# A change to a kernel

A Trainium2 kernel in raw Bass. Each change is traced through the code before it is run; then its result is given, and at the end why.

## The inputs

From the reference program:

~~~python
kernel_name = 'mk_perceiver_d2_seqx_r2_81bd69'
~~~

The reference program's inputs, by name, type and shape:

~~~text
x: float32 [4, 128, 512]
ctx_1024: float32 [4, 2048, 512]
mask_BxS2_bk0: bool [4, 2048]
L0_xattn_Wq: float32 [512, 512]
L0_xattn_bq: float32 [512]
L0_xattn_Wk: float32 [512, 512]
L0_xattn_bk: float32 [512]
L0_xattn_Wv: float32 [512, 512]
L0_xattn_bv: float32 [512]
L0_xattn_Wo: float32 [512, 512]
L0_xattn_bo: float32 [512]
L0_attn_mask: bool [1024, 1024]
L0_attn_Wq: float32 [512, 512]
L0_attn_bq: float32 [512]
L0_attn_Wk: float32 [512, 512]
L0_attn_bk: float32 [512]
L0_attn_Wv: float32 [512, 512]
L0_attn_bv: float32 [512]
L0_attn_Wo: float32 [512, 512]
L0_attn_bo: float32 [512]
L0_ffn_clip_x: float32 [1]
L0_ffn_clip_down: float32 [1]
L0_ffn_w_gate: float32 [1408, 512]
L0_ffn_w_up: float32 [1408, 512]
L0_ffn_w_down: float32 [512, 1408]
L1_xattn_ln_x_g: float32 [512]
L1_xattn_ln_x_b: float32 [512]
L1_xattn_ln_l_g: float32 [512]
L1_xattn_ln_l_b: float32 [512]
L1_xattn_Wq: float32 [512, 1024]
L1_xattn_Wkv: float32 [512, 2048]
L1_xattn_Wout: float32 [1024, 512]
L1_xattn_ln_o_g: float32 [512]
L1_xattn_ln_o_b: float32 [512]
L1_attn_W_qkv: float32 [1536, 512]
L1_attn_b_qkv: float32 [1536]
L1_ffn_w1: float32 [512, 2048]
L1_ffn_b1: float32 [2048]
L1_ffn_w2: float32 [2048, 512]
L1_ffn_b2: float32 [512]
~~~

## The kernel

This version passes the check below. Parts that the changes do not touch are left out, as marked.

~~~python
from contextlib import ExitStack
import concourse.bass as bass
from concourse import mybir
P = 128
B = 4
D = 512
KT = D // P
SKV = 2048
CH = 512
NCH = B * SKV // CH
H = 16
F0 = 1408
FT0 = F0 // P
F1 = 2048
FT1 = F1 // P
BANK = 512
EPS = 1e-5
X_SCALE = 16.0
W_SCALE = 64.0
UNSCALE = 1.0 / (X_SCALE * W_SCALE)
# ... lines 21 to 25 left out
F16 = mybir.dt.float16
# ... lines 27 to 31 left out
def first(c):
# ... lines 33 to 42 left out
    def sb(self, name, shape, dt=F32):
        return self.ctx.enter_context(self.nc.sbuf_tensor(f"{self.prefix}_{name}", shape, dt))
    def sem(self, name):
        SPENT.append(self.nc.alloc_semaphore(f"{self.prefix}_{name}"))
        return SPENT[-1]
SPENT = []
def clear_semaphores(nc):
# ... lines 50 to 56 stand in the diff
        veps, std, rstd = m.sb("veps", [P, B]), m.sb("std", [P, B]), m.sb("rstd", [P, B])
        stats_done, moments_done, var_done = m.sem("stats_done"), m.sem("moments_done"), m.sem("var_done")
        std_done, rstd_done, z_done = m.sem("std_done"), m.sem("rstd_done"), m.sem("z_done")
        turned, copied_a, copied_v = m.sem("turned"), m.sem("copied_a"), m.sem("copied_v")
        with nc.Block() as block:
            @block.sync
            def _(sp):
                load(sp, loads)
            if clear is not None:
                @block.gpsimd
                def _(pool):
                    clear(pool)
            @block.vector
            def _(dve):
                for b in range(B):
                    nc.vector.bn_stats(stats[:, b, :], src[:, b, :]).then_inc(stats_done, 1)
# ... lines 73 to 76 left out
                if twice:
# ... lines 78 to 82 left out
                nc.vector.reciprocal(rstd[:], std[:]).then_inc(rstd_done, 1)
                dve.wait_ge(rstd_done, 1)
# ... lines 85 to 91 stand in the diff
                        dve.wait_ge(turned, k + 1)
                        if affine is None:
                            nc.vector.tensor_copy(zT[:, k, :], g.PS[:, k, :]).then_inc(copied_v, 1)
                        else:
                            nc.vector.tensor_scalar(zT[:, k, :], g.PS[:, k, :], affine[0][:, k:k + 1],
                                                    affine[1][:, k:k + 1], ALU.mult, ALU.add)\
                                .then_inc(copied_v, 1)
            @block.scalar
            def _(act):
                if copies is not None:
                    copies(act, 0)
                act.wait_ge(var_done, 1)
# ... lines 104 to 110 stand in the diff
                        act.wait_ge(turned, k + 1)
                        if affine is None:
                            nc.scalar.copy(zT[:, k, :], g.PS[:, k, :]).then_inc(copied_a, 1)
                        else:
                            nc.scalar.activation(zT[:, k, :], g.PS[:, k, :], ACT.Identity,
                                                 bias=affine[1][:, k:k + 1], scale=affine[0][:, k:k + 1])\
                                .then_inc(copied_a, 1)
            if turns is not None:
# ... lines 119 to 125 stand in the diff
                    idle_matmuls(nc, g, 32)
                    for b in range(B):
                        pe.wait_ge(z_done, b + 1)
                        for k in range(KT):
                            t = nc.tensor.transpose(g.PS[:, k, b * P:(b + 1) * P],
                                                    z[:, b, k * P:(k + 1) * P], g.ident[:])
                            if b == B - 1:
                                t.then_inc(turned, 1)
# ... lines 134 to 137 left out
def load(sp, loads):
    for dst, src, sem in loads:
        sp.dma_start(dst, src).then_inc(sem, 16)
def add_product(nc, g, name, a, w, bias, loaded, largest=None, shifts=None, wholes=None):
    with ExitStack() as ctx:
        m = Memory(nc, ctx, name)
        aT = m.sb("aT", [P, KT, D])
        turned, copied_a, copied_v = m.sem("turned"), m.sem("copied_a"), m.sem("copied_v")
        product, based, added = m.sem("product"), m.sem("based"), m.sem("added")
        with nc.Block() as block:
            @block.tensor
            def _(pe):
                for k in range(KT):
# ... lines 151 to 153 left out
                    t.then_inc(turned, 1)
                    idle_matmuls(nc, g, 3 if k < KT - 1 else 12)
                pe.wait_ge(loaded, 32)
                pe.wait_ge(copied_a, 2)
                pe.wait_ge(copied_v, 2)
# ... lines 159 to 164 left out
            def _(act):
                for k in (0, 2):
                    act.wait_ge(turned, k + 1)
                    nc.scalar.copy(aT[:, k, :], g.PS[:, k, :]).then_inc(copied_a, 1)
# ... lines 169 to 175 left out
            def _(dve):
                for k in (1, 3):
                    dve.wait_ge(turned, k + 1)
                    nc.vector.tensor_copy(aT[:, k, :], g.PS[:, k, :]).then_inc(copied_v, 1)
# ... lines 180 to 189 left out
def context_attention_0(nc, g, d):
    DH, HG, W = D // H, 4, 33
# ... lines 192 to 195 left out
    with ExitStack() as ctx:
# ... lines 197 to 206 left out
        with ExitStack() as sub:
# ... lines 208 to 217 left out
            zT = s.sb("zT", [P, KT, D])
# ... lines 219 to 226 left out
            w_in, w_hi_done, w_lo_done = [s.sem("w_in0"), s.sem("w_in1")], s.sem("w_hi_done"), s.sem("w_lo_done")
# ... lines 228 to 239 left out
            def clear(pool):
# ... lines 241 to 246 left out
            layer_norm(nc, g, "a0ln", g.x, z, zT, clear=clear,
                       loads=[(wq[:].rearrange("p k n -> p (k n)"), d["L0x_wqT"], loaded),
# ... lines 249 to 257 left out
            with nc.Block() as block:
# ... lines 259 to 323 left out
                def _(act):
# ... lines 325 to 330 left out
                    def value_hi(c, t):
# ... lines 332 to 334 left out
                        nc.scalar.activation(v_hi[c % 2][:, t, :, 0:DH], g.PS[:, J0 + t % 2, :], ACT.Copy,
                                             scale=UNSCALE).then_inc(v_hi_done, 1)
# ... lines 337 to 354 left out
                    for f in range(KT):
                        act.wait_ge(product, f + 1)
                        nc.scalar.activation(qf[:, f, :], g.PS[:, f, :], ACT.Identity, bias=bqs[:, f:f + 1],
                                             scale=DH ** -0.5).then_inc(q_done, 1)
# ... lines 359 to 374 left out
                def _(dve):
                    def context_lo(c, k):
                        e = c % 2
                        dve.wait_ge(c_hi_done, KT * c + k + 1)
                        nc.vector.scalar_tensor_tensor(out=c_lo[e][:, k, :], in0=cf[e][:, k * CH:(k + 1) * CH],
                                                       scalar=X_SCALE, in1=c_hi[e][:, k, :],
                                                       op0=ALU.mult, op1=ALU.subtract).then_inc(c_lo_done, 1)
                    def split_lo(c, n):
                        if n < 4:
                            dve.wait_ge(k_hi_done, 4 * c + n + 1)
                            nc.vector.scalar_tensor_tensor(out=k_lo[:, n, :], in0=g.PS[:, J0 + n % 2, :],
                                                           scalar=UNSCALE, in1=k_hi[:, n, :], op0=ALU.mult,
                                                           op1=ALU.subtract).then_inc(k_lo_done, 1)
                        else:
                            t = n - 4
                            dve.wait_ge(v_hi_done, 4 * c + t + 1)
                            nc.vector.scalar_tensor_tensor(
                                out=v_lo[c % 2][:, t, :, 0:DH],
                                in0=g.PS[:, J0 + t % 2, :].rearrange("p (h n) -> p h n", h=H), scalar=UNSCALE,
                                in1=v_hi[c % 2][:, t, :, 0:DH], op0=ALU.mult, op1=ALU.subtract).then_inc(v_lo_done, 1)
# ... lines 395 to 410 left out
                    for i, (hi, lo) in enumerate(((wk_hi, wk_lo), (wv_hi, wv_lo))):
                        dve.wait_ge(w_hi_done, i + 1)
                        nc.vector.scalar_tensor_tensor(out=lo[:], in0=w_raw[:, i, :], scalar=W_SCALE, in1=hi[:],
                                                       op0=ALU.mult, op1=ALU.subtract).then_inc(w_lo_done, 1)
# ... lines 415 to 421 left out
                    for n in range(8):
                        split_lo(0, n)
                        if n == 3:
# ... lines 425 to 427 left out
                            nc.vector.tensor_tensor(cq_lo, cq[:], cq_hi, ALU.subtract).then_inc(cq_lo_done, 1)
# ... lines 429 to 449 left out
                def _(pe):
                    def project(c, n):
# ... lines 452 to 462 left out
                        step = 0
# ... lines 464 to 514 left out
                    for n in range(8):
                        pe.wait_ge(w_lo_done, 1 if n < 4 else 2)
# ... lines 517 to 532 left out
        with ExitStack() as sub:
            s = Memory(nc, sub, "a0o")
            a = s.sb("a", [P, B, D])
            wo, bo, out_loaded = s.sb("wo", [P, KT, D]), s.sb("bo", [P, D]), s.sem("out_loaded")
# ... lines 537 to 560 left out
            add_product(nc, g, "a0p", a, wo, bo, out_loaded)
def linear_attention_0(nc, g, d, qw):
    DH, HG, W = D // H, 4, 33
    with ExitStack() as ctx:
        m = Memory(nc, ctx, "l0")
        q, k, v = m.sb("q", [P, B, KT, HG * P]), m.sb("k", [P, KT, D]), m.sb("v", [P, B, H, W])
        with ExitStack() as sub:
            s = Memory(nc, sub, "l0q")
# ... lines 569 to 575 stand in the diff
            cleared, v_done = s.sem("cleared"), s.sem("v_done")
            def weights(i, name):
                return w[:, i % 2, :, :].rearrange("p k n -> p (k n)"), d[name], w_in[i]
            layer_norm(nc, g, "l0ln", g.x, z, zT,
                       loads=[weights(0, "L0a_wqT"), (bias[:, 0, :], d["L0a_bq"], w_in[0]),
                              weights(1, "L0a_wkT"), (bias[:, 1, :], d["L0a_bk"], w_in[1]),
                              (bv[:], d["L0a_bv"].broadcast_to([P, D]), w_in[2])])
            with nc.Block() as block:
# ... lines 584 to 611 left out
                def _(act):
                    for n in range(2 * KT):
                        act.wait_ge(neg_done, n + 1)
                        nc.scalar.activation(ex[:, n, :], ex[:, n, :], ACT.Exp).then_inc(exp_done, 1)
                @block.vector
                def _(dve):
                    def both_signs(n):
# ... lines 619 to 623 left out
                        nc.vector.tensor_scalar(pos[:, n, :], g.PS[:, n, :], y_bias, 0.0, ALU.add, ALU.max).then_inc(pos_done, 1)
# ... lines 625 to 658 left out
        wo, bo, out_loaded = m.sb("wo", [P, KT, D]), m.sb("bo", [P, D]), m.sem("out_loaded")
# ... lines 660 to 743 left out
class QuantisedWeights:
# ... lines 745 to 747 left out
    def __init__(self, nc, m):
# ... lines 749 to 751 left out
        self.scale = {"w_gate": m.sb("sg", [P, FT0]), "w_up": m.sb("su", [P, FT0]), "w_down": m.sb("sd", [P, KT])}
# ... lines 753 to 759 left out
        self.turned, self.copied = m.sem("turned"), m.sem("copied")
# ... lines 761 to 784 left out
    def shift(self, act, name):
# ... lines 786 to 789 left out
        for i in range(self.TILES[name]):
            self.nc.scalar.activation(w[:, i, :], w[:, i, :], ACT.Identity, bias=self.round[:, 0:1],
                                      scale=self.inv[:, j, i:i + 1]).then_inc(self.shifted, 1)
    def whole(self, pool, name):
# ... lines 794 to 800 left out
    def turn(self, g, pe, name, i, bank):
# ... lines 802 to 804 left out
        for k in range(KT):
            src = o[:, k, i * P:(i + 1) * P] if name == "w_down" else o[:, i, k * P:(k + 1) * P]
# ... lines 807 to 816 left out
def quantised_ffn_0(nc, g, d, qw):
    with ExitStack() as ctx:
# ... lines 819 to 823 left out
        scaled, w_hi_done, w_lo_done = m.sem("scaled"), m.sem("w_hi_done"), m.sem("w_lo_done")
# ... lines 825 to 837 left out
        layer_norm(nc, g, "f0ln", g.x, z, turns=gate_turns, copies=gate_copies,
                   loads=[(clip[:, 0:1], d["clip_x"].broadcast_to([P, 1]), clip_in),
# ... lines 840 to 850 left out
        clip_exp, step, top_done, all_done = m.sem("clip_exp"), m.sem("step"), m.sem("top_done"), m.sem("all_done")
        zq_done, turned, copied_a, copied_v = m.sem("zq_done"), m.sem("turned"), m.sem("copied_a"), m.sem("copied_v")
# ... lines 853 to 856 left out
        with nc.Block() as block:
            @block.gpsimd
            def _(pool):
                nc.gpsimd.memset(ones[:], 1.0).then_inc(ones_set, 1)
                hi, lo = g.next_weights[0]
                pool.wait_ge(diag_done, KT)
                pool.wait_ge(raw_in[0], 16)
                nc.gpsimd.tensor_scalar(raw[:, 0, :], raw[:, 0, :], W_SCALE, 0.0, ALU.mult, ALU.add).then_inc(scaled, 1)
                pool.wait_ge(scaled, 1)
                nc.gpsimd.tensor_scalar(hi[:], raw[:, 0, :], 1.0, 0.0, ALU.mult, ALU.add).then_inc(w_hi_done, 1)
                pool.wait_ge(w_hi_done, 1)
                nc.gpsimd.tensor_tensor(lo[:], raw[:, 0, :], hi[:], ALU.subtract).then_inc(w_lo_done, 1)
                hi, lo = g.next_weights[1]
                pool.wait_ge(wv_hi_done, 4)
                nc.gpsimd.tensor_tensor(lo[:], raw[:, 1, :], hi[:], ALU.subtract).then_inc(w_lo_done, 1)
            @block.scalar
            def _(act):
                act.wait_ge(clip_in, 32)
                nc.scalar.activation(cexp[:], clip[:], ACT.Exp, scale=-1.0).then_inc(clip_exp, 1)
                for i in range(FT0):
                    qw.keep(g, act, "w_up", i, 4 + i % 4)
                for k in (0, 1):
                    act.wait_ge(turned, k + 1)
                    nc.scalar.copy(zqT[:, k, :], g.PS[:, k, 0:256].bitcast(BF16)).then_inc(copied_a, 1)
                act.wait_ge(scale_done, 2)
                for i in range(FT0):
# ... lines 883 to 892 left out
                    elif i < 8:
                        act.wait_ge(wv_scaled, i // 2 + 1)
                        nc.scalar.copy(g.next_weights[1][0][:, part], raw[:, 1, part]).then_inc(wv_hi_done, 1)
                for i in range(5):
                    qw.keep(g, act, "w_down", i, (0, 2)[i % 2])
                for i in range(FT0):
# ... lines 899 to 901 left out
                    nc.scalar.activation(hq[:, i, :], hT[:, i, :], ACT.Copy, bias=-ROUND).then_inc(hq_done, 1)
            @block.vector
            def _(dve):
                count = [0]
                def one(ins):
                    ins.then_inc(step, 1)
                    count[0] += 1
                    dve.wait_ge(step, count[0])
# ... lines 910 to 925 left out
                for b in range(B):
                    one(nc.vector.tensor_scalar(zt[:, b, :], z[:, b, :], inv[:, 0:1], 127.0, ALU.mult, ALU.min))
                    one(nc.vector.tensor_scalar(zt[:, b, :], zt[:, b, :], -128.0, ROUND, ALU.max, ALU.add))
                    nc.vector.tensor_scalar(zq[:, b, :], zt[:, b, :], ROUND, None, ALU.subtract).then_inc(zq_done, 1)
                for k in (2, 3):
                    dve.wait_ge(turned, k + 1)
                    nc.vector.tensor_copy(zqT[:, k, :], g.PS[:, k, 0:256].bitcast(BF16)).then_inc(copied_v, 1)
# ... lines 933 to 964 left out
            def _(pe):
# ... lines 966 to 981 left out
                for b in range(B):
                    pe.wait_ge(zq_done, b + 1)
                    for k in range(KT):
                        t = nc.tensor.transpose(g.PS[:, k, 0:256].bitcast(BF16)[:, b * P:(b + 1) * P],
                                                zq[:, b, k * P:(k + 1) * P], g.identb[:])
                        if b == B - 1:
                            t.then_inc(turned, 1)
                pe.wait_ge(copied_a, 2)
                pe.wait_ge(copied_v, 2)
# ... lines 991 to 1028 left out
def context_attention_1(nc, g, d):
    HF, DH, W = 2, 64, 65
    FT = H // HF
    NT = CH // P
# ... lines 1033 to 1045 left out
    PLACE = {use: n for n, use in enumerate(RING_ORDER)}
# ... lines 1047 to 1058 left out
    def sums_by(j, gp, side):
        return B * GQ + 4 * (j - 1) + 2 * gp + side + 1
# ... lines 1061 to 1067 stand in the diff
        q_hi, q_lo = m_.sb("q_hi", [P, B, FT, P], F16), m_.sb("q_lo", [P, B, FT, P], F16)
        top = m_.sb("top", [P, B, H])
        x_hi = [m_.sb(f"x_hi{i}", [P, KT, CH], F16) for i in range(2)]
        x_lo = [m_.sb(f"x_lo{i}", [P, KT, CH], F16) for i in range(2)]
        gx, bx, maskc = m_.sb("gx", [P, KT]), m_.sb("bx", [P, KT]), m_.sb("maskc", [P, NCH * NT])
        negones, ident2 = m_.sb("negones", [P, P], BF16), m_.sb("ident2", [P, DH], BF16)
        wk, wv = [[w[:].rearrange("p (k n) -> p k n", k=KT) for w in halves] for halves in g.next_weights]
# ... lines 1075 to 1139 left out
        def inverse_root(act, c):
# ... lines 1141 to 1143 left out
            nc.scalar.activation(y0[:], lnv[:], ACT.Exp, scale=-0.5).then_inc(y0_done, 1)
# ... lines 1145 to 1163 left out
        with ExitStack() as sub:
# ... lines 1165 to 1169 left out
            layer_norm(nc, g, "a1in", g.x, z, lT, affine=(gl, bl), ready=(affine_in, 32), twice=True,
                       loads=[(gl[:], d["L1x_gl"], affine_in), (bl[:], d["L1x_bl"], affine_in),
# ... lines 1172 to 1180 left out
            with nc.Block() as block:
# ... lines 1182 to 1185 left out
                def _(pool):
                    nc.gpsimd.tensor_scalar(x_hi[0][:], lT[:], X_SCALE, 0.0, ALU.mult, ALU.add).then_inc(x_hi_done, 1)
# ... lines 1188 to 1213 left out
                def _(dve):
# ... lines 1215 to 1217 left out
                    nc.vector.tensor_scalar(gx[:], cols[:, 0, :], X_SCALE, None, ALU.mult).then_inc(made, 1)
                    nc.vector.tensor_scalar(bx[:], cols[:, 1, :], X_SCALE, None, ALU.mult).then_inc(made, 1)
                    nc.vector.tensor_scalar(maskc[:], mask8[:], -MASKED, MASKED, ALU.mult, ALU.add).then_inc(made, 1)
                    dve.wait_ge(x_hi_done, 1)
                    nc.vector.scalar_tensor_tensor(out=x_lo[0][:].rearrange("p k n -> p (k n)"),
                                                   in0=lT[:].rearrange("p k n -> p (k n)"), scalar=X_SCALE,
                                                   in1=x_hi[0][:].rearrange("p k n -> p (k n)"), op0=ALU.mult,
                                                   op1=ALU.subtract).then_inc(x_lo_done, 1)
# ... lines 1226 to 1230 left out
                    for f in range(FT):
# ... lines 1232 to 1234 left out
                        nc.vector.tensor_tensor(q_lo[:, :, f, :], qf[:, f, :].rearrange("p (b n) -> p b n", b=B),
                                                q_hi[:, :, f, :], ALU.subtract).then_inc(lo_done, 1)
                        if 3 <= f < 3 + KT:
                            context_lo(dve, 0, f - 3)
        def mm_keys(out, e, f):
            step = 0
# ... lines 1241 to 1246 left out
        def mm_values(out, e, t, group):
            step = 0
# ... lines 1249 to 1255 left out
        with ExitStack() as sub:
# ... lines 1257 to 1288 left out
            with nc.Block() as block:
# ... lines 1290 to 1353 left out
                def _(act):
                    def evacuate(j, v):
                        e, n = j % 2, v // 2
                        if v % 2 == 0:
# ... lines 1358 to 1360 left out
                            nc.scalar.activation(k_hi[e][:, n, :], g.PS[:, ring_bank("keys", j, n), :], ACT.Copy,
                                                 scale=UNSCALE).then_inc(k_hi_done, 1)
# ... lines 1363 to 1399 left out
                def _(dve):
# ... lines 1401 to 1450 left out
                    def new_top(j, gq):
# ... lines 1452 to 1466 left out
                        nc.vector.tensor_tensor(drop[:, j % 2, hs].rearrange("p (f s) -> p f s", s=2), tb, tn,
                                                ALU.subtract).then_inc(drop_done, 1)
# ... lines 1469 to 1554 left out
                def _(pe):
# ... lines 1556 to 1615 left out
                    def output(j, v):
                        t, gp, side = tile_of(v), group_of(v), side_of(v)
                        pe.wait_ge(v_lo_done, 8 * j + NT * gp + t + 1)
                        if j == 0:
                            first, last = True, True
                            if v >= 2:
                                pe.wait_ge(acc_done, v - 1)
                        else:
                            first, last = t == 0, t == NT - 1
# ... lines 1625 to 1644 left out
                    for j in range(NJ):
                        for v in range(UNITS):
                            if v % 2 == 0:
# ... lines 1648 to 1650 left out
                                elif j + 1 < NJ:
# ... lines 1652 to 1654 left out
                            elif j >= 1:
                                output(j - 1, UNITS - LAG + v)
                            if j + 1 < NJ:
                                project(j + 1, v)
                    for v in range(UNITS - LAG, UNITS):
# ... lines 1660 to 1665 stand in the diff
    N = B * KT
    RING = (5, 6, 7, 0, 1, 2)
    SCORES, TURNS, OUTS = (5, 6, 7), (3, 4), (0, 1, 2)
    with ExitStack() as ctx:
# ... lines 1670 to 1672 left out
        wqk_hi, wqk_lo = [acc[:].rearrange("p b h w -> p (b h w)").bitcast(F16)[:, 8 * D * i:8 * D * (i + 1)]
                          .rearrange("p (k n) -> p k n", k=KT) for i in range(2)]
        wv_hi, wv_lo = s.sb("wv_hi", [P, KT, D], F16), s.sb("wv_lo", [P, KT, D], F16)
# ... lines 1676 to 1678 left out
        z_hi, z_lo = s.sb("z_hi", [P, KT, D], F16), s.sb("z_lo", [P, KT, D], F16)
# ... lines 1680 to 1693 left out
        x_done, xstats_done, xmv_done, xvar_done, xstd_done, xrstd_done, z_done = (s.sem(n) for n in (
            "x_done", "xstats_done", "xmv_done", "xvar_done", "xstd_done", "xrstd_done", "z_done"))
# ... lines 1696 to 1701 stand in the diff
        p_turned, p_copied, outputs, srec_done, y_done, final = (s.sem(n) for n in (
            "p_turned", "p_copied", "outputs", "srec_done", "y_done", "final"))
        def pairs(ap):
            return ap.rearrange("p (h n two) -> p h n two", h=H, two=2)
        def rotate(eng, ops, i, b, parts, rotated):
            c = cs[:].unsqueeze(1).to_broadcast([P, H, DH // 2])
            n = sn[:].unsqueeze(1).to_broadcast([P, H, DH // 2])
            src, dst, e, t = pairs(raw[:, i, b % 2, :]), pairs(rot[:, i, b % 2, :]), pairs(ta[:, i, :]), pairs(tb[:, i, :])
            if b >= 1:
                eng.wait_ge(rotated, 2 * b)
            ops.tensor_tensor(e[:, :, :, 0], src[:, :, :, 0], c, ALU.mult).then_inc(parts, 1)
            ops.tensor_tensor(e[:, :, :, 1], src[:, :, :, 0], n, ALU.mult).then_inc(parts, 1)
            ops.tensor_tensor(t[:, :, :, 0], src[:, :, :, 1], n, ALU.mult).then_inc(parts, 1)
            ops.tensor_tensor(t[:, :, :, 1], src[:, :, :, 1], c, ALU.mult).then_inc(parts, 1)
# ... lines 1716 to 1718 left out
            ops.tensor_tensor(dst[:, :, :, 0], e[:, :, :, 0], t[:, :, :, 0], ALU.subtract).then_inc(rotated, 1)
            ops.tensor_tensor(dst[:, :, :, 1], e[:, :, :, 1], t[:, :, :, 1], ALU.add).then_inc(rotated, 1)
        def tokens(b):
            return slice(b * P, (b + 1) * P)
        def piece(n):
# ... lines 1724 to 1726 left out
            cols = slice(i * D, (i + 1) * D)
            return wqk[:, k, cols], wqk_hi[:, k, cols], wqk_lo[:, k, cols]
        with nc.Block() as block:
            @block.sync
            def _(sp):
                sp.dma_start(bo[:], d["L1x_bo"].broadcast_to([P, D])).then_inc(rows_in, 16)
                sp.dma_start(go[:], d["L1x_go"].broadcast_to([P, D])).then_inc(rows_in, 16)
                sp.dma_start(bias[:], d["L1a_b"].broadcast_to([P, 3 * D])).then_inc(rows_in, 16)
# ... lines 1735 to 1740 stand in the diff
                nc.gpsimd.memset(v[:, :, :, W - 1:W], 1.0).then_inc(ones_set, 1)
# ... lines 1742 to 1746 left out
                for i in range(2 * B):
                    b, cols = i // 2, slice(256 * (i % 2), 256 * (i % 2) + 256)
# ... lines 1749 to 1752 left out
            def _(pe):
# ... lines 1754 to 1780 left out
                def project(b, i):
# ... lines 1782 to 1784 left out
                    if b == 0:
                        pe.wait_ge(w_lo_done, KT * (i + 1))
                    if n >= 6:
                        pe.wait_ge(based, n - 5)
                    step = 0
                    for left, part in ((z_hi, 0), (z_lo, 0), (z_hi, 1)):
                        for k in range(KT):
                            right = (wv_hi, wv_lo)[part][:, k, :] if i == 2 else \
# ... lines 1793 to 1875 left out
            def _(act):
# ... lines 1877 to 1889 left out
                def copy_z(b):
                    act.wait_ge(z_turned, b + 1)
                    nc.scalar.activation(z_hi[:, :, tokens(b)], g.PS[:, RING[(3 * b + 2) % 6], :]
                                         .rearrange("p (k n) -> p k n", k=KT), ACT.Copy, scale=X_SCALE).then_inc(z_hi_done, 1)
                def weight_hi(n):
                    if n == 0:
                        act.wait_ge(a_done, B)
                        act.wait_ge(weights_in, 32)
                    if n == 2 * KT:
                        act.wait_ge(wv_in, 16)
                    src, hi, lo = piece(n)
                    nc.scalar.activation(hi, src, ACT.Copy, scale=W_SCALE).then_inc(w_hi_done, 1)
                def copy_rotated(b):
                    act.wait_ge(q_turned, b + 1)
                    nc.scalar.activation(qT[:, :, tokens(b)], g.PS[:, 3, :].rearrange("p (k n) -> p k n", k=KT), ACT.Copy,
                                         scale=DH ** -0.5).then_inc(q_out, 1)
# ... lines 1906 to 1915 left out
                for n in range(KT):
                    weight_hi(n)
                for b in range(B):
                    copy_o(b)
                    if b + 1 < B:
                        copy_a(b + 1)
                        weight_hi(KT + 2 * b)
                        weight_hi(KT + 2 * b + 1)
                    roots(b)
                    if b == B - 2:
                        weight_hi(3 * KT - 2)
                        weight_hi(3 * KT - 1)
# ... lines 1928 to 1930 left out
                for b in range(1, B):
# ... lines 1932 to 1937 stand in the diff
                        act.wait_ge(less_done, n + 1)
# ... lines 1939 to 1947 left out
            def _(dve):
# ... lines 1949 to 1951 left out
                def add_normalised(b):
                    one = slice(b, b + 1)
# ... lines 1954 to 1999 left out
                def weight_lo(n):
                    dve.wait_ge(w_hi_done, n + 1)
                    src, hi, lo = piece(n)
                    nc.vector.scalar_tensor_tensor(out=lo, in0=src, scalar=W_SCALE, in1=hi, op0=ALU.mult,
                                                   op1=ALU.subtract).then_inc(w_lo_done, 1)
                def split_z(b):
                    dve.wait_ge(z_hi_done, b + 1)
                    nc.vector.scalar_tensor_tensor(
                        out=z_lo[:, :, tokens(b)], in0=g.PS[:, RING[(3 * b + 2) % 6], :].rearrange("p (k n) -> p k n", k=KT),
                        scalar=X_SCALE, in1=z_hi[:, :, tokens(b)], op0=ALU.mult, op1=ALU.subtract).then_inc(z_lo_done, 1)
# ... lines 2010 to 2034 left out
                for n in range(KT):
                    weight_lo(n)
                for b in range(B):
                    add_normalised(b)
                    normalise(b)
                    if b < B - 1:
                        weight_lo(KT + 2 * b)
                        weight_lo(KT + 2 * b + 1)
                    if b == B - 2:
                        weight_lo(3 * KT - 2)
                        weight_lo(3 * KT - 1)
                        split_z(0)
                for b in range(B):
                    add_bias(b, 0)
                    dve.wait_ge(based, 3 * b + 1)
                    rotate(dve, nc.vector, 0, b, q_parts, q_rot)
                    if b + 1 < B:
# ... lines 2052 to 2057 stand in the diff
                    if n >= 6 and n % 2 == 0:
                        divide_outputs((n - 6) // 2)
def fixed_point_ffn_1(nc, g, d, out):
    GRID = 64.0
# ... lines 2062 to 2079 stand in the diff
        u = m.sb("u", [P, 4, D])
        c, k, g0, g1 = (m.sb(n, [P, 3, D]) for n in ("c", "k", "g0", "g1"))
        o = m.sb("o", [P, B, D])
        based, biased, product, u_done, h_done, c_done, k_done, t_done = (m.sem(n) for n in (
# ... lines 2084 to 2089 stand in the diff
            def _(sp):
                for b in range(B):
                    sp.wait_ge(x_done, b + 1)
                    sp.dma_start(out[b], g.x[:, b, :]).then_inc(stored, 16)
                sp.wait_ge(stored, 16 * B)
# ... lines 2095 to 2107 stand in the diff
                    if f == 0:
                        pe.wait_ge(w2_in, 16)
                    for b in range(B):
                        mm = nc.tensor.matmul(g.PS[:, 4 + b, :], y[:, f, b * P:(b + 1) * P], w2[:, f, :],
                                              start=(f == 0), stop=(f == FT1 - 1))
                        if f == FT1 - 1:
                            mm.then_inc(outputs, 1)
                for f in range(FT1 + LAG):
                    if f < FT1:
                        hidden(f)
                    if f >= LAG:
# ... lines 2119 to 2131 stand in the diff
                    if f >= 3:
                        act.wait_ge(y_done, f - 2)
                    nc.scalar.activation(g0[:, i, :], k[:, i, :], ACT.Gelu, scale=0.25, bias=low[:, 0:1])\
                        .then_inc(g0_done, 1)
                    nc.scalar.activation(g1[:, i, :], k[:, i, :], ACT.Gelu, scale=0.25, bias=high[:, 0:1])\
                        .then_inc(g1_done, 1)
                    nc.scalar.activation(u[:, f % 4, :], u[:, f % 4, :], ACT.Relu, scale=GRID, bias=knee[:, 0:1])\
                        .then_inc(hm_done, 1)
                def nearest(f):
                    act.wait_ge(y4_done, f + 1)
                    nc.scalar.activation(g0[:, f % 3, :], g0[:, f % 3, :], ACT.Copy, scale=ONE, bias=ROUND)\
# ... lines 2143 to 2145 left out
                for n in range(FT1 + 1):
                    if n + 1 < FT1:
                        grid(n + 1)
                    if n < FT1:
# ... lines 2150 to 2155 stand in the diff
                nc.gpsimd.memset(high[:], 0.25 - ROUND / 4).then_inc(based, 1)
# ... lines 2157 to 2162 stand in the diff
                def segment(f):
                    U, C, K = u[:, f % 4, :], c[:, f % 3, :], k[:, f % 3, :]
                    dve.wait_ge(u_done, f + 1)
                    nc.vector.tensor_scalar(U, U, GROUND, GROUND, ALU.add, ALU.subtract).then_inc(h_done, 1)
# ... lines 2167 to 2169 left out
                    nc.vector.tensor_scalar(C, U, 1024.0 / GRID, -1024.0 / GRID, ALU.min, ALU.max)\
# ... lines 2171 to 2174 left out
                    nc.vector.tensor_scalar(K, C, -31.5 / GRID, ROUND, ALU.add, ALU.add).then_inc(k_done, 1)
                    dve.wait_ge(k_done, f + 1)
                    nc.vector.scalar_tensor_tensor(out=C, in0=K, scalar=ROUND, in1=C, op0=ALU.subtract,
                                                   op1=ALU.subtract).then_inc(t_done, 1)
                def between(f):
                    C, G0, G1 = c[:, f % 3, :], g0[:, f % 3, :], g1[:, f % 3, :]
                    dve.wait_ge(g1_done, f + 1)
                    nc.vector.tensor_tensor(G1, G1, G0, ALU.subtract).then_inc(rise_done, 1)
# ... lines 2183 to 2186 left out
                    nc.vector.tensor_tensor(G0, G0, G1, ALU.subtract).then_inc(y4_done, 1)
                def whole(f):
                    dve.wait_ge(yr_done, f + 1)
                    dve.wait_ge(hm_done, f + 1)
                    nc.vector.scalar_tensor_tensor(out=y[:, f, :], in0=g0[:, f % 3, :], scalar=ROUND,
                                                   in1=u[:, f % 4, :], op0=ALU.subtract, op1=ALU.add)\
                        .then_inc(y_done, 1)
                for n in range(FT1 + 2):
                    if n >= 2:
# ... lines 2196 to 2201 stand in the diff
                for b in range(B):
                    dve.wait_ge(outputs, b + 1)
                    nc.vector.tensor_tensor(o[:, b, :], g.PS[:, 4 + b, :], b2s[:], ALU.add).then_inc(o_done, 1)
                    dve.wait_ge(o_done, b + 1)
                    nc.vector.tensor_scalar(o[:, b, :], o[:, b, :], ROUND, ROUND, ALU.add, ALU.subtract)\
                        .then_inc(or_done, 1)
                    dve.wait_ge(or_done, b + 1)
                    nc.vector.scalar_tensor_tensor(out=g.x[:, b, :], in0=o[:, b, :], scalar=1.0 / ONE,
# ... lines 2210 to 2212 left out
def program(nc, d, out):
    SPENT.clear()
    with ExitStack() as ctx:
# ... lines 2216 to 2218 left out
        g.PS = ctx.enter_context(nc.psum_tensor("PS", [P, 8, BANK], F32))
# ... lines 2220 to 2229 left out
                nc.vector.tensor_copy(g.identb[:], g.ident[:]).then_inc(made, 1)
                dve.wait_ge(made, 1)
# ... lines 2232 to 2241 stand in the diff
                quantised_ffn_0(nc, g, d, qw)
                clear_semaphores(nc)
# ... lines 2244 to 2312 left out
~~~

## The check

Each version is built for the chip and then run in the instruction-level simulator with its race detector on. The run must end, and the outputs must be finite and agree with the reference within bounds. A version can fail by a data race, a semaphore race, a deadlock, NaN or inf, wrong values, a read of memory that it has not written, or a refusal by the build. The simulator fills memory that was never written with NaN and refuses most reads of bytes that still belong to an earlier tile. The race detector takes semaphore waits and drains, with what follows from them, as order. Queue order serves between TensorE's matmuls and transposes, except in the row-tile case below; on another engine it does not order a compute instruction's write after an earlier compute instruction's read, whatever the distance. It also counts as data races, when nothing orders them, two engines on one PSUM bank and 32-partition quadrant, reads included; two matmuls from different row tiles of one tiling mode into one bank and quadrant; and two Pool instructions in which different Q7 cores both read or both write the same 16 partitions, the cores being counted from each operand's start partition. A wait on an engine's compute instruction covers its earlier compute instructions. Most reads of SBUF or PSUM bytes last written under another tensor's name are refused, padding included.

## Change 1, to the kernel above

~~~diff
--- before.py
+++ after.py
@@ -50,7 +50,8 @@
     nc.clear_and_free_semaphores(SPENT)
     SPENT.clear()
     nc.all_engine_barrier()
-def layer_norm(nc, g, name, src, z, zT=None, affine=None, ready=None, twice=False, loads=(), clear=None, turns=None, copies=None):
+def layer_norm(nc, g, name, src, z, zT=None, affine=None, ready=None, twice=False, loads=(), clear=None, turns=None, copies=None,
+               split=None):
     with ExitStack() as ctx:
         m = Memory(nc, ctx, name)
         stats, mv = m.sb("stats", [P, B, 6]), m.sb("mv", [P, B, 2])
@@ -85,7 +86,13 @@
                 for b in range(B):
                     nc.vector.tensor_scalar(z[:, b, :], src[:, b, :], mv[:, b, 0:1], rstd[:, b:b + 1],
                                             ALU.subtract, ALU.mult).then_inc(z_done, 1)
-                if zT is not None:
+                if split is not None:
+                    for k in range(KT):
+                        dve.wait_ge(copied_a, k + 1)
+                        nc.vector.scalar_tensor_tensor(out=split[1][:, k, :], in0=g.PS[:, k, :], scalar=X_SCALE,
+                                                       in1=split[0][:, k, :], op0=ALU.mult, op1=ALU.subtract)\
+                            .then_inc(copied_v, 1)
+                elif zT is not None:
                     if ready is not None:
                         dve.wait_ge(*ready)
                     for k in (2, 3):
@@ -104,7 +111,12 @@
                 nc.scalar.activation(std[:], veps[:], ACT.Sqrt).then_inc(std_done, 1)
                 if copies is not None:
                     copies(act, 1)
-                if zT is not None:
+                if split is not None:
+                    for k in range(KT):
+                        act.wait_ge(turned, k + 1)
+                        nc.scalar.activation(split[0][:, k, :], g.PS[:, k, :], ACT.Copy, scale=X_SCALE)\
+                            .then_inc(copied_a, 1)
+                elif zT is not None:
                     if ready is not None:
                         act.wait_ge(*ready)
                     for k in (0, 1):
@@ -119,7 +131,7 @@
                 @block.tensor
                 def _(pe):
                     turns(pe)
-            if zT is not None:
+            if zT is not None or split is not None:
                 @block.tensor
                 def _(pe):
                     pe.wait_ge(stats_done, 1)
@@ -569,7 +581,7 @@
             z, zT = q[:, 0, :, :], s.sb("zT", [P, KT, D])
             w = s.sb("w", [P, 2, KT, D])
             bias, bv = s.sb("bias", [P, 2, KT]), s.sb("bv", [P, D])
-            ex, pos = [g.next[:, 2 * i:2 * i + 2, :].rearrange("p i n -> p (i n)").bitcast(F32)
+            ex, pos = [g.next[i][:].rearrange("p i n -> p (i n)").bitcast(F32)
                        .rearrange("p (k n) -> p k n", k=2 * KT) for i in range(2)]
             w_in = [s.sem(f"w_in{i}") for i in range(3)]
             product, neg_done, exp_done, pos_done, phi_done = s.sem("product"), s.sem("neg_done"), s.sem("exp_done"), s.sem("pos_done"), s.sem("phi_done")
@@ -1061,7 +1073,7 @@
     with ExitStack() as ctx:
         acc = Memory(nc, ctx, "a1").sb("acc", [P, B, H, W])
         weights_in = Memory(nc, ctx, "a1").sem("weights_in")
-        wo, wqk = [g.next[:, 2 * i:2 * i + 2, :].rearrange("p i n -> p (i n)").bitcast(F32) for i in range(2)]
+        wo, wqk = [g.next[i][:].rearrange("p i n -> p (i n)").bitcast(F32) for i in range(2)]
         wo, wqk = wo.rearrange("p (k n) -> p k n", k=FT), wqk.rearrange("p (k n) -> p k n", k=KT)
         loop = ctx.enter_context(ExitStack())
         m_ = Memory(nc, loop, "a1")
@@ -1660,6 +1672,10 @@
                         output(NCH, v)
         loop.close()
         latents_tail(nc, g, d, acc, wo, wqk, weights_in)
+def first_rows(g):
+    space = g.next[1][:].rearrange("p i n -> p (i n)")
+    whole, hi, lo = space[:, 0:8 * D].bitcast(F32), space[:, 8 * D:12 * D], space[:, 12 * D:16 * D]
+    return [ap.rearrange("p (k n) -> p k n", k=KT) for ap in (whole, hi, lo)]
 def latents_tail(nc, g, d, acc, wo, wqk, weights_in):
     DHX, WX, FT = 64, 65, 8
     DH, HG, W = D // H, 4, 33
@@ -1696,6 +1712,8 @@
         z_turned, z_hi_done, z_lo_done, projected, based = (s.sem(n) for n in (
             "z_turned", "z_hi_done", "z_lo_done", "projected", "based"))
         w_hi_done, w_lo_done = s.sem("w_hi_done"), s.sem("w_lo_done")
+        first_in, first_hi_done, first_lo_done = s.sem("first_in"), s.sem("first_hi_done"), s.sem("first_lo_done")
+        first, first_hi, first_lo = first_rows(g)
         q_parts, k_parts, q_rot, k_rot = (s.sem(n) for n in ("q_parts", "k_parts", "q_rot", "k_rot"))
         q_turned, k_turned, q_out, k_out, warmed = (s.sem(n) for n in ("q_turned", "k_turned", "q_out", "k_out", "warmed"))
         scores, top_done, less_done, exp_done = (s.sem(n) for n in ("scores", "top_done", "less_done", "exp_done"))
@@ -1735,6 +1753,8 @@
                 sp.dma_start(cs[:], d["cos"]).then_inc(rows_in, 16)
                 sp.dma_start(sn[:], d["sin"]).then_inc(rows_in, 16)
                 sp.dma_start(wv[:], d["L1a_wT"].rearrange("p (k n) -> p k n", k=KT)[:, :, 2 * D:3 * D]).then_inc(wv_in, 16)
+                sp.wait_ge(w_lo_done, 2 * KT)
+                sp.dma_start(first, d["w1"].rearrange("p (k n) -> p k n", k=KT)[:, :, 0:D]).then_inc(first_in, 16)
             @block.gpsimd
             def _(pool):
                 nc.gpsimd.memset(warm[:], 0.0).then_inc(warmed, 1)
@@ -1932,6 +1952,11 @@
                     copy_z(b)
                     if b >= 2:
                         copy_rotated(b - 2)
+                        for f in (2 * b - 4, 2 * b - 3):
+                            act.wait_ge(first_in, 16)
+                            n = slice(f * P, (f + 1) * P)
+                            nc.scalar.activation(first_hi[:, :, n], first[:, :, n], ACT.Copy, scale=W_SCALE)\
+                                .then_inc(first_hi_done, 1)
                 copy_rotated(B - 2)
                 for n in range(N + 1):
                     if n < N:
@@ -2052,6 +2077,13 @@
                         split_z(b + 1)
                     add_bias(b, 1)
                     add_bias(b, 2)
+                    if b in (1, 2):
+                        for f in (2 * b - 2, 2 * b - 1):
+                            n = slice(f * P, (f + 1) * P)
+                            dve.wait_ge(first_hi_done, f + 1)
+                            nc.vector.scalar_tensor_tensor(out=first_lo[:, :, n], in0=first[:, :, n], scalar=W_SCALE,
+                                                           in1=first_hi[:, :, n], op0=ALU.mult, op1=ALU.subtract)\
+                                .then_inc(first_lo_done, 1)
                 for n in range(N + 5):
                     if n < N:
                         attend(n)
@@ -2062,18 +2094,24 @@
     GROUND = ROUND / GRID
     ONE = 256.0
     LAG = 4
+    AHEAD = 4
     with ExitStack() as ctx:
         m = Memory(nc, ctx, "f1")
-        z, zT = m.sb("z", [P, B, D]), m.sb("zT", [P, KT, D])
-        w1, w2 = m.sb("w1", [P, KT, F1]), m.sb("w2", [P, FT1, D])
+        z = m.sb("z", [P, B, D])
+        z_hi, z_lo = m.sb("z_hi", [P, KT, D], F16), m.sb("z_lo", [P, KT, D], F16)
+        w1, w2 = m.sb("w1", [P, KT, F1 - D]), m.sb("w2", [P, FT1, D])
+        w1_hi, w1_lo = m.sb("w1_hi", [P, KT, F1 - D], F16), m.sb("w1_lo", [P, KT, F1 - D], F16)
+        first, first_hi, first_lo = first_rows(g)
         b1, b1s, b2, b2s = m.sb("b1", [P, FT1]), m.sb("b1s", [P, FT1]), m.sb("b2", [P, D]), m.sb("b2s", [P, D])
         low, high, knee = m.sb("low", [P, 1]), m.sb("high", [P, 1]), m.sb("knee", [P, 1])
         w2_in, b_in = m.sem("w2_in"), m.sem("b_in")
-        w1_in = [m.sem(f"w1_in{i}") for i in range(4)]
+        w1_in = [m.sem(f"w1_in{i}") for i in range(3)]
         w1d = d["w1"].rearrange("p (k n) -> p k n", k=KT)
-        quarters = [slice(i * F1 // 4, (i + 1) * F1 // 4) for i in range(4)]
-        layer_norm(nc, g, "f1ln", g.x, z, zT,
-                   loads=[(w1[:, :, n], w1d[:, :, n], w1_in[i]) for i, n in enumerate(quarters)]
+        quarters = [slice(i * D, (i + 1) * D) for i in range(3)]
+        def later(f):
+            return slice((f - AHEAD) * P, (f - AHEAD + 1) * P)
+        layer_norm(nc, g, "f1ln", g.x, z, split=(z_hi, z_lo),
+                   loads=[(w1[:, :, n], w1d[:, :, D + n.start:D + n.stop], w1_in[i]) for i, n in enumerate(quarters)]
                    + [(b1[:], d["b1"], b_in), (b2[:], d["b2"].broadcast_to([P, D]), b_in),
                       (w2[:].rearrange("p k n -> p (k n)"), d["w2"], w2_in)])
         y = m.sb("y", [P, FT1, D])
@@ -2084,6 +2122,7 @@
             "based", "biased", "product", "u_done", "h_done", "c_done", "k_done", "t_done"))
         g0_done, g1_done, rise_done, td_done, y4_done, yr_done, hm_done, y_done = (m.sem(n) for n in (
             "g0_done", "g1_done", "rise_done", "td_done", "y4_done", "yr_done", "hm_done", "y_done"))
+        w1_hi_done, w1_lo_done = m.sem("w1_hi_done"), m.sem("w1_lo_done")
         outputs, o_done, or_done, x_done, stored = (m.sem(n) for n in ("outputs", "o_done", "or_done", "x_done", "stored"))
         with nc.Block() as block:
             @block.sync
@@ -2095,13 +2134,17 @@
             @block.tensor
             def _(pe):
                 def hidden(f):
-                    if f % (FT1 // 4) == 0:
-                        pe.wait_ge(w1_in[f // (FT1 // 4)], 16)
                     if f >= 4:
                         pe.wait_ge(u_done, f - 3)
-                    for t in range(KT):
-                        mm = nc.tensor.matmul(g.PS[:, f % 4, :], w1[:, t, f * P:(f + 1) * P], zT[:, t, :],
-                                              start=(t == 0), stop=(t == KT - 1))
+                    if f >= AHEAD:
+                        pe.wait_ge(w1_lo_done, f - AHEAD + 1)
+                    hi, lo, n = (first_hi, first_lo, slice(f * P, (f + 1) * P)) if f < AHEAD else (w1_hi, w1_lo, later(f))
+                    step = 0
+                    for w, right in ((hi, z_hi), (hi, z_lo), (lo, z_hi)):
+                        for t in range(KT):
+                            mm = nc.tensor.matmul(g.PS[:, f % 4, :], w[:, t, n], right[:, t, :],
+                                                  start=(step == 0), stop=(step == 3 * KT - 1))
+                            step += 1
                     mm.then_inc(product, 1)
                 def output(f):
                     pe.wait_ge(y_done, f + 1)
@@ -2119,13 +2162,18 @@
                         output(f - LAG)
             @block.scalar
             def _(act):
+                def weight_hi(f):
+                    if f % AHEAD == 0:
+                        act.wait_ge(w1_in[f // AHEAD - 1], 16)
+                    n = later(f)
+                    nc.scalar.activation(w1_hi[:, :, n], w1[:, :, n], ACT.Copy, scale=W_SCALE).then_inc(w1_hi_done, 1)
                 act.wait_ge(biased, 1)
                 def grid(f):
                     act.wait_ge(product, f + 1)
                     if f >= 4:
                         act.wait_ge(y_done, f - 3)
                     nc.scalar.activation(u[:, f % 4, :], g.PS[:, f % 4, :], ACT.Identity, bias=b1s[:, f:f + 1],
-                                         scale=ONE / GRID).then_inc(u_done, 1)
+                                         scale=ONE / GRID * UNSCALE).then_inc(u_done, 1)
                 def ends(f):
                     i = f % 3
                     act.wait_ge(k_done, f + 1)
@@ -2150,6 +2198,8 @@
                         ends(n)
                     if n >= 1:
                         nearest(n - 1)
+                    if n + AHEAD < FT1:
+                        weight_hi(n + AHEAD)
             @block.gpsimd
             def _(pool):
                 nc.gpsimd.memset(low[:], -ROUND / 4).then_inc(based, 1)
@@ -2157,6 +2207,12 @@
                 nc.gpsimd.memset(knee[:], -1024.0).then_inc(based, 1)
             @block.vector
             def _(dve):
+                def weight_lo(f):
+                    n = later(f)
+                    dve.wait_ge(w1_hi_done, f - AHEAD + 1)
+                    nc.vector.scalar_tensor_tensor(out=w1_lo[:, :, n], in0=w1[:, :, n], scalar=W_SCALE,
+                                                   in1=w1_hi[:, :, n], op0=ALU.mult, op1=ALU.subtract)\
+                        .then_inc(w1_lo_done, 1)
                 dve.wait_ge(b_in, 32)
                 nc.vector.tensor_scalar(b1s[:], b1[:], ONE / GRID, None, ALU.mult).then_inc(biased, 1)
                 nc.vector.tensor_scalar(b2s[:], b2[:], ONE, None, ALU.mult).then_inc(biased, 1)
@@ -2196,6 +2252,8 @@
                         whole(n - 2)
                     if n < FT1:
                         segment(n)
+                    if n >= 1 and n - 1 + AHEAD < FT1:
+                        weight_lo(n - 1 + AHEAD)
                     if 1 <= n <= FT1:
                         between(n - 1)
                 dve.wait_ge(biased, 2)
@@ -2232,10 +2290,11 @@
         clear_semaphores(nc)
         context_attention_0(nc, g, d)
         clear_semaphores(nc)
+        kept = m.sb("kept", [P, 2, KT * 1024], F16)
         with ExitStack() as sub:
             s = Memory(nc, sub, "w")
-            g.next = s.sb("next", [P, 4, KT * 1024], F16)
-            g.next_weights = [(g.next[:, 2 * i, :], g.next[:, 2 * i + 1, :]) for i in range(2)]
+            g.next = [s.sb("next", [P, 2, KT * 1024], F16), kept]
+            g.next_weights = [(space[:, 0, :], space[:, 1, :]) for space in g.next]
             with ExitStack() as inner:
                 qw = QuantisedWeights(nc, Memory(nc, inner, "qw"))
                 linear_attention_0(nc, g, d, qw)
~~~

### Trace

1. Hunks in order.
 - `layer_norm` gains `split`: ACT and DVE branches on PSUM banks 0–3, with `copied_a` and `copied_v`. The PE transpose block is also enabled for `split`.
 - `ex, pos`, `wo, wqk` now take `g.next[i]`.
 - New `first_rows` makes three views on `g.next[1]`.
 - `latents_tail`: three semaphores, one SP wait and DMA, four ACT casts, four DVE residuals.
 - `fixed_point_ffn_1`: `zT` becomes `z_hi/z_lo`, `w1` shrinks to 1536 columns, `w1_hi/w1_lo` and two semaphores are new. `hidden` runs 12 fp16 matmuls, `grid` is rescaled, and `weight_hi`/`weight_lo` enter the loops.
 - `program`: `kept` is allocated outside `sub`, and `next` is halved.

2. Views. `kept` is [P, 2, 4096] F16, which flattens to 8192 elements. `whole` takes 0:4096, bitcast to 2048 F32, viewed [4, 512]. `hi` is 4096:6144 and `lo` is 6144:8192, each [4, 512]. They are disjoint and in bounds. `ex, pos` and `wo, wqk` each keep 4096 F32 per half as before. `next_weights` keeps (hi, lo) pairs of [P, 4096]. Every alias of the second half carries the name of `kept`, so no name crossing arises.

3. Does the `split` branch collide on PSUM? PE writes bank k for b = 0..3 and increments `turned` only at b = 3, after bank k's last transpose. ACT waits `turned >= k + 1` and reads bank k, and DVE waits `copied_a >= k + 1` and reads the same bank. PE has then left bank k, and ACT goes on to bank k+1. For k=0: ACT done gives copied_a 1, DVE reads bank 0, ACT reads bank 1. For k=3: copied_a 4. ACT and DVE never share a bank. DVE takes one PSUM input (`g.PS`) and one SBUF input (`split[0]`), within the Trainium skill's PSUM page limit of one PSUM tensor input. Outputs are fp16 in SBUF, so its rule on narrow PSUM writes is not touched. Lines 134–137 after the transposes are left out.

4. Is the tail DMA into `first` ordered after the last readers of `wqk`? SP: `sp.wait_ge(w_lo_done, 2 * KT)`, value 8. DVE issues `weight_lo` for 0..3, then 4,5 at b=0, 6,7 at b=1, then 8..11 at b=2. Value 8 therefore means pieces 0..7, the whole of `wqk`. Each waited `w_hi_done >= n + 1`, so ACT's reads are also finished. Pieces from 8 wait `wv_in`, so they belong to `wv`. Products use `wqk_hi/wqk_lo`, which lie in `acc`. The original `wqk` load was awaited through `weights_in` 32. The DMA touches `whole` only.

5. The `first_hi` and `first_lo` bytes are also old `wqk` bytes (k = 2 and 3). Queue order on ACT or DVE would not order these writes after their own earlier reads. ACT's first cast follows `first_in >= 16`, which follows w_lo_done 8. DVE's first residual follows `first_hi_done`. So both writes lie behind semaphores covering every old read. Each residual f waits f + 1, and ACT emits f = 0,1 at b=2 and 2,3 at b=3: counts 1..4 in order.

6. Do the new waits in the tail close a cycle? DVE at b=1 runs `split_z(2)`, `add_bias(1, 1)`, `add_bias(1, 2)`, then waits first_hi_done 1. ACT reaches that after `copy_z(2)` and `copy_rotated(0)`. `copy_rotated(0)` needs q_turned 1, which needs `rotate` 0, done at DVE b=0. The PE order in 1754–1875 is partly left out. The old code already required `copy_rotated(0)` before `copy_z(3)`, hence before `split_z(3)`, so PE's first q turn cannot sit behind a product of token block 3. Products of block 2 need `based` up to 3 and `z_lo` of block 2, both issued before the new wait. Turning z 3 into bank `RING[5]` would at most need the bias of n=5, issued before the wait too.

7. At DVE b=2 the wait for first_hi_done 3 needs ACT's `copy_z(3)` and `copy_rotated(1)`. `split_z(3)` stands before the new wait, and `rotate` 1 was at b=1. Products of block 3 need `based` at most 11 − 5 = 6, reached at b=1. Nothing printed for the second turn needs DVE's b=3 work. SP's wait of 8 is met in the earlier DVE loop, so `first_in` needs nothing later. No cycle follows from the printed lines.

8. Name shadowing: the module has `def first(c)`, and `first` now becomes a local of the tail and the FFN. A call `first(...)` in either would fail at build. No printed line of either calls it; its argument `c` is the chunk name elsewhere and neither function walks chunks. The left-out lines cannot be checked further. Loop variables named `n` are rebound by each following `for n`, so those slices do no harm.

9. FFN operands. `first_hi/first_lo` were written in the tail and `z_hi/z_lo` in the layer-norm block. `hidden(0..3)` has no wait on them. The passing kernel read `zT` across the same block boundary without a wait, and printed uses such as `z` in the quantised FFN also depend on the block end; `first_*` are a further block back. No wait is removed for these. The removed `w1_in` waits on PE move to ACT: f=4, 8, 12 use `w1_in[0..2]`, and `later(4)` is 0:128, `later(15)` is 1408:1536. DMA quarter i loads source columns 512 + 512i, which is f = 4+4i onward. Indices agree.

10. FFN loops. ACT n=0: `grid(1)`, `ends(0)`, `weight_hi(4)`, count 1. DVE n=1: `segment(1)`, `weight_lo(4)` waits 1, then `between(0)`. PE `hidden(4)` waits u_done 1 and w1_lo_done 1. ACT n=3 runs `grid(4)` needing product 5 and y_done 1, the latter from `whole(0)` at DVE n=2. Middle: ACT n=7 runs `grid(8)`; `hidden(8)` needs w1_lo_done 5, from DVE n=5, which needs w1_hi_done 5 from ACT n=4. PE's `output(3)` before it needs y_done 4, from DVE n=5. Last: `weight_hi(15)` at ACT n=11, `weight_lo(15)` at DVE n=12, `hidden(15)` needs 12, and `grid(15)` is ACT n=14. Every dependency points to an earlier trip, so no deadlock.

11. Races in the FFN: each f has its own columns of `w1_hi/w1_lo`, written once. DVE reads `w1` through w1_hi_done, whose ACT instruction follows the DMA wait. PE waits on w1_lo_done, which covers w1_hi. Bank f % 4 reuse still waits u_done f − 3, and banks 4..7 are untouched.

12. Values: z × 16 and w × 64 as hi·hi + hi·lo + lo·hi give 1024 times the product. `ONE / GRID * UNSCALE` undoes it, with `b1s` at ONE/GRID. Start at step 0 and stop at step 11 form one group per bank. The dropped lo·lo term is about 2^-22 relative, so only rare grid ties could move by one step.

13. Space in the FFN, bytes per partition: x 8192, kept 16384, identities 768, z 8192, z halves 8192, w1 24576, w2 32768, w1 halves 24576, biases 4224, small columns 12, y 32768, u 8192, c/k/g0/g1 24576, o 8192. Sum 201612 against about 212,800, about 11 KiB spare. This takes the FFN to be outside `sub`, as the move of `kept` implies; that call is left out. Inside `sub`, `next` plus `kept` equals the old size.

14. Weighing: no fault found. The riskiest new access is the `first` DMA over live `wqk` bytes, closed by `sp.wait_ge(w_lo_done, 2 * KT)`. Residual doubts are the unprinted PE order of the tail, the name `first`, and unseen persistent buffers. The forecast is a pass.

Verdict before the run: it passes the check (chance of passing: 82 in 100).

### Result

The version passed the check. It also gave the right result on a Trainium2 chip.

## Why change 1 passed

A near version read memory that it had not written, or went out of bounds:

~~~text
RuntimeError: Attempt to read data for sbuf tensor w_next (id: 51) accessed memory that's potentially conflicting with
  - f1_w1 (line 44, 
~~~

From that version to this one:

~~~diff
--- before.py
+++ after.py
@@ -582,5 +582,5 @@
             w = s.sb("w", [P, 2, KT, D])
             bias, bv = s.sb("bias", [P, 2, KT]), s.sb("bv", [P, D])
-            ex, pos = [g.next[:, 2 * i:2 * i + 2, :].rearrange("p i n -> p (i n)").bitcast(F32)
+            ex, pos = [g.next[i][:].rearrange("p i n -> p (i n)").bitcast(F32)
                        .rearrange("p (k n) -> p k n", k=2 * KT) for i in range(2)]
             w_in = [s.sem(f"w_in{i}") for i in range(3)]
@@ -1074,5 +1074,5 @@
         acc = Memory(nc, ctx, "a1").sb("acc", [P, B, H, W])
         weights_in = Memory(nc, ctx, "a1").sem("weights_in")
-        wo, wqk = [g.next[:, 2 * i:2 * i + 2, :].rearrange("p i n -> p (i n)").bitcast(F32) for i in range(2)]
+        wo, wqk = [g.next[i][:].rearrange("p i n -> p (i n)").bitcast(F32) for i in range(2)]
         wo, wqk = wo.rearrange("p (k n) -> p k n", k=FT), wqk.rearrange("p (k n) -> p k n", k=KT)
         loop = ctx.enter_context(ExitStack())
@@ -1674,5 +1674,5 @@
         latents_tail(nc, g, d, acc, wo, wqk, weights_in)
 def first_rows(g):
-    space = g.next[:, 2:4, :].rearrange("p i n -> p (i n)")
+    space = g.next[1][:].rearrange("p i n -> p (i n)")
     whole, hi, lo = space[:, 0:8 * D].bitcast(F32), space[:, 8 * D:12 * D], space[:, 12 * D:16 * D]
     return [ap.rearrange("p (k n) -> p k n", k=KT) for ap in (whole, hi, lo)]
@@ -2291,8 +2291,9 @@
         context_attention_0(nc, g, d)
         clear_semaphores(nc)
+        kept = m.sb("kept", [P, 2, KT * 1024], F16)
         with ExitStack() as sub:
             s = Memory(nc, sub, "w")
-            g.next = s.sb("next", [P, 4, KT * 1024], F16)
-            g.next_weights = [(g.next[:, 2 * i, :], g.next[:, 2 * i + 1, :]) for i in range(2)]
+            g.next = [s.sb("next", [P, 2, KT * 1024], F16), kept]
+            g.next_weights = [(space[:, 0, :], space[:, 1, :]) for space in g.next]
             with ExitStack() as inner:
                 qw = QuantisedWeights(nc, Memory(nc, inner, "qw"))
~~~

The riskiest point is lifetime. `latents_tail` writes `first`, `first_hi` and `first_lo`, and `hidden(0)` to `hidden(3)` read the two halves in `fixed_point_ffn_1`, after that function has allocated `w1` and its other buffers. `space = g.next[1][:].rearrange(...)` places them in `kept`, and `kept = m.sb("kept", [P, 2, KT * 1024], F16)` stands before `with ExitStack() as sub:`, so closing `sub` does not free those bytes.

In the near version `first_rows` used `g.next[:, 2:4, :]`, a tensor entered in `sub`. The message names a read of `w_next` that conflicts with `f1_w1`: the space had been released and given to `w1`. The reader is likely the `hidden` matmul on `first_hi` or `first_lo`, though the printed part of the message does not name the instruction. The deciding rule, from the check and the message, is that most reads through a tensor are refused once its bytes were last written under another tensor's name.

The reuse inside the tail also holds: `sp.wait_ge(w_lo_done, 2 * KT)` waits for value 8, after all eight `wqk` pieces, before the new DMA writes.

The version also gave the right result on a chip. The near version on a chip: not run.

The trace in hindsight. The forecast was right. Steps 2 and 13 decided it, by keeping the second half under the name `kept` and inferring that the FFN runs outside `sub`; the message supports that inference. The trace ranked the tail DMA as riskiest and met the lifetime of the `first` views past the close of `sub` only through the space count of step 13.

Step 10 is false in "Every dependency points to an earlier trip": `ends(n)` waits `k_done` n + 1 from `segment(n)`, the same trip number on DVE. `nearest(n - 1)` likewise waits `y4_done` n from `between(n - 1)`, which DVE also runs in trip n. No cycle follows, because no printed wait in DVE's trip n needs an ACT result of that trip. The 201612 bytes recount correctly.

Steps 3, 4, 6, 7, 8 and 13 leaned partly on left-out lines. The pass settles, for the simulator, the tail's PE order, the name `first` and the space.

To carry over. When a change prefetches data in one function for use in a later one, check which `ExitStack` owns the buffer and whether it stays open past the last read, with the later function's allocations counted against it.
